# A change to a kernel

A Trainium2 kernel in Tile for eight cores. Each change is traced through the code before it is run; then its result is given, and at the end why.

## The inputs

From the reference program:

~~~python
kernel_name = 'mk_macaron_d2_jaxref_r8_83d8ac'
~~~

The reference program's inputs, by name, type and shape, before any split over the cores:

~~~text
L0_attn_x: bfloat16 [16, 512, 128]
L0_attn_Wq: bfloat16 [128, 128]
L0_attn_bq: bfloat16 [128]
L0_attn_Wk: bfloat16 [128, 128]
L0_attn_bk: bfloat16 [128]
L0_attn_Wv: bfloat16 [128, 128]
L0_attn_bv: bfloat16 [128]
L0_attn_Wo: bfloat16 [128, 128]
L0_attn_bo: bfloat16 [128]
L0_ffn_router_w: bfloat16 [128, 8]
L0_ffn_w1: bfloat16 [8, 128, 256]
L0_ffn_w3: bfloat16 [8, 128, 256]
L0_ffn_w2: bfloat16 [8, 256, 128]
L1_attn_ln_w: bfloat16 [128]
L1_attn_ln_b: bfloat16 [128]
L1_attn_W_qkv: bfloat16 [128, 384]
L1_attn_b_qkv: bfloat16 [384]
L1_attn_W_proj: bfloat16 [128, 128]
L1_attn_b_proj: bfloat16 [128]
L1_ffn_Wg: bfloat16 [128, 8]
L1_ffn_bg: bfloat16 [8]
L1_ffn_W1: bfloat16 [8, 128, 512]
L1_ffn_b1: bfloat16 [8, 512]
L1_ffn_W2: bfloat16 [8, 512, 128]
L1_ffn_b2: bfloat16 [8, 128]
~~~

## The kernel

This version passes the check below.

~~~python
import concourse.bass as bass
import concourse.tile as tile
from concourse import mybir
BF = mybir.dt.bfloat16
HF = mybir.dt.float16
F32 = mybir.dt.float32
AF = mybir.ActivationFunctionType
OP = mybir.AluOpType
AX = mybir.AxisListType
P = 128
NPE = 2
NB = 2
NT = 4
T = 512
E = 8
EPS = 1e-5
SCALE = 1.0 / (8.0 ** 0.5)
SHIFT1 = 30.0
def input_shard_spec():
    return {"L0_attn_x": (("core_a", "core_b", "hbm"), None, None)}
def kernel(tc, ins, outs):
    nc = tc.nc
    V, S, G, PE, SY = nc.vector, nc.scalar, nc.gpsimd, nc.tensor, nc.sync
    from contextlib import ExitStack
    ctx = ExitStack()
    with ctx:
        cp = ctx.enter_context(tc.sbuf_pool(name="consts", bufs=1))
        wk = ctx.enter_context(tc.sbuf_pool(name="work", bufs=3))
        sm = ctx.enter_context(tc.sbuf_pool(name="small", bufs=4))
        pp = ctx.enter_context(tc.sbuf_pool(name="probs", bufs=2))
        dp = ctx.enter_context(tc.tile_pool(name="scratch", bufs=2, space=bass.MemoryType.DRAM))
        ps = ctx.enter_context(tc.psum_pool(name="mm", bufs=4))
        py = ctx.enter_context(tc.psum_pool(name="y", bufs=2))
        pm = ctx.enter_context(tc.psum_pool(name="misc", bufs=2))
        xb = cp.tile([P, NB * NT, P], BF, name="xb")
        rw = cp.tile([P, E], BF, name="rw")
        w1 = cp.tile([P, E, 256], BF, name="w1")
        w3 = cp.tile([P, E, 256], BF, name="w3")
        w2 = cp.tile([P, E, 2, P], BF, name="w2")
        def ldx(b):
            SY.dma_start(out=xb[:, b * NT:(b + 1) * NT, :],
                         in_=ins["L0_attn_x"][b].rearrange("(p t) h -> p t h", t=NT))
        ldx(0)
        SY.dma_start(out=rw[:], in_=ins["L0_ffn_router_w"][:, :])
        for (a, z) in ((0, 2), (2, 8)):
            SY.dma_start(out=w1[:, a:z], in_=ins["L0_ffn_w1"][a:z].rearrange("e h f -> h e f"))
            SY.dma_start(out=w3[:, a:z], in_=ins["L0_ffn_w3"][a:z].rearrange("e h f -> h e f"))
            SY.dma_start(out=w2[:, a:z], in_=ins["L0_ffn_w2"][a:z].rearrange("e (f c) h -> f e c h", f=P))
            if a == 0:
                ldx(1)
        wraw = cp.tile([P, 4, P], BF, name="wraw")
        bcols = cp.tile([P, 8], BF, name="bcols")
        wqkv1 = cp.tile([P, 3 * P], BF, name="wqkv1")
        wproj1 = cp.tile([P, P], BF, name="wproj1")
        bob = cp.tile([P, 2, P], BF, name="bob")
        wg = cp.tile([P, E], BF, name="wg")
        bgb = cp.tile([P, E], BF, name="bgb")
        W1 = cp.tile([P, E, 512], BF, name="W1")
        b1r = cp.tile([E, T], BF, name="b1r")
        W2 = cp.tile([P, E, 4, P], BF, name="W2")
        def load_late():
            for a in range(0, E, 4):
                SY.dma_start(out=W1[:, a:a + 4], in_=ins["L1_ffn_W1"][a:a + 4].rearrange("e h f -> h e f"))
                SY.dma_start(out=W2[:, a:a + 4], in_=ins["L1_ffn_W2"][a:a + 4].rearrange("e (f c) h -> f e c h", f=P))
        b2 = cp.tile([E, P], BF, name="b2")
        def load_mid():
            for i, n in enumerate(("Wq", "Wk", "Wv", "Wo")):
                SY.dma_start(out=wraw[:, i, :], in_=ins["L0_attn_" + n][:, :])
            colsrc = [ins["L0_attn_bq"], ins["L0_attn_bk"], ins["L0_attn_bv"],
                      ins["L1_attn_b_qkv"][0:128], ins["L1_attn_b_qkv"][128:256], ins["L1_attn_b_qkv"][256:384],
                      ins["L1_attn_ln_w"], ins["L1_attn_ln_b"]]
            with nc.allow_non_contiguous_dma(reason="bias columns"):
                for i, s_ in enumerate(colsrc):
                    SY.dma_start(out=bcols[:, i:i + 1], in_=s_.rearrange("(p o) -> p o", o=1))
            SY.dma_start(out=wqkv1[:], in_=ins["L1_attn_W_qkv"][:, :])
            SY.dma_start(out=wproj1[:], in_=ins["L1_attn_W_proj"][:, :])
            SY.dma_start(out=bob[:, 0, :], in_=ins["L0_attn_bo"][:].partition_broadcast(P))
            SY.dma_start(out=bob[:, 1, :], in_=ins["L1_attn_b_proj"][:].partition_broadcast(P))
            SY.dma_start(out=wg[:], in_=ins["L1_ffn_Wg"][:, :])
            SY.dma_start(out=bgb[:], in_=ins["L1_ffn_bg"][:].partition_broadcast(P))
            SY.dma_start(out=b1r[:], in_=ins["L1_ffn_b1"][:, :])
            SY.dma_start(out=b2[:], in_=ins["L1_ffn_b2"][:, :])
        S.preload_act_table_set("silu_and_others")
        mhalf = cp.tile([P, 8], F32, name="mhalf")
        G.memset(mhalf[:], -0.5)
        ident = cp.tile([P, P], BF, name="ident")
        G.memset(ident[:], 0.0)
        G.affine_select(out=ident[:], in_=ident[:], compare_op=OP.not_equal, fill=1.0, base=0,
                        pattern=[[-1, P]], channel_multiplier=1)
        identh = cp.tile([P, P], HF, name="identh")
        V.tensor_copy(identh[:], ident[:])
        sel = cp.tile([E, E, P], BF, name="sel")
        G.memset(sel[:], 0.0)
        G.affine_select(out=sel[:], in_=sel[:], compare_op=OP.not_equal, fill=1.0, base=0,
                        pattern=[[-1, E], [0, P]], channel_multiplier=1)
        p0bufs = [cp.tile([P, 4, 4, 256], BF, name="p0_%d" % i) for i in range(2)]
        nshift = cp.tile([P, 1], F32, name="nshift")
        G.memset(nshift[:], -SHIFT1)
        def mm1(out, lhsT, rhs, start=True, stop=True, **kw):
            PE.matmul(out, lhsT, rhs, start=start, stop=stop, **kw)
        def stats(src, nm):
            st = sm.tile([P, NT, 6], F32, name="st")
            mv = sm.tile([P, NT, 2], F32, name="mv")
            for t in range(NT):
                V.bn_stats(st[:, t, :], src[:, t, :])
                V.bn_aggr(mv[:, t, :], st[:, t, :])
            ve = sm.tile([P, NT], F32, name="ve")
            V.tensor_scalar(ve[:], mv[:, :, 1], EPS, None, OP.add)
            rstd = sm.tile([P, NT], F32, name="rstd")
            G.tensor_tensor(rstd[:], ve[:], mhalf[:, 0:NT], OP.pow)
            return mv, rstd
        def normT(src, mv, rs, natural=False):
            xn = wk.tile([P, NT, P], HF, name="xn")
            tp = pm.tile([P, NT, P], HF, name="tp", tag="misc")
            xT = wk.tile([P, T], HF, name="xT")
            for t in range(NT):
                V.tensor_scalar(xn[:, t, :], src[:, t, :], mv[:, t, 0:1], rs[:, t:t + 1], OP.subtract, OP.mult)
                PE.transpose(tp[:, t, :], xn[:, t, :], identh[:])
            if natural:
                V.tensor_copy(xT[:].rearrange("h (p t) -> h t p", t=NT), tp[:])
            else:
                V.tensor_copy(xT[:], tp[:].rearrange("p t q -> p (t q)"))
            return xT
        def route(xT, wr, bias, eps):
            lp = pm.tile([P, NT, E], F32, name="lp", tag="misc")
            for t in range(NT):
                mm1(lp[:, t, :], xT[:, t * P:(t + 1) * P], wr[:])
            l = sm.tile([P, NT, E], F32, name="l")
            if bias is None:
                V.tensor_copy(l[:], lp[:])
            else:
                V.tensor_tensor(l[:], lp[:], bias[:].unsqueeze(1).to_broadcast([P, NT, E]), OP.add)
            m8 = sm.tile([P, NT, E], F32, name="m8")
            for t in range(NT):
                V.max(m8[:, t, :], l[:, t, :])
            d = sm.tile([P, NT, E], F32, name="d")
            V.tensor_tensor(d[:], l[:], m8[:, :, 0:1].to_broadcast([P, NT, E]), OP.subtract)
            th = sm.tile([P, NT, E], F32, name="th")
            S.activation(th[:], d[:], AF.Tanh, scale=0.5)
            msk = sm.tile([P, NT, E], F32, name="msk")
            V.tensor_tensor(msk[:], l[:], m8[:, :, 1:2].to_broadcast([P, NT, E]), OP.is_ge)
            den = sm.tile([P, NT, E], F32, name="den")
            V.tensor_scalar(den[:], th[:], -1.0, 1.0, OP.mult, OP.add)
            V.reciprocal(den[:], den[:])
            ex = sm.tile([P, NT, E], F32, name="ex")
            V.scalar_tensor_tensor(ex[:], th[:], 1.0, den[:], OP.add, OP.mult)
            em = sm.tile([P, NT, E], F32, name="em")
            V.tensor_tensor(em[:], ex[:], msk[:], OP.mult)
            s2 = sm.tile([P, NT], F32, name="s2")
            V.tensor_reduce(s2[:], em[:], AX.X, OP.add)
            if eps:
                s8 = sm.tile([P, NT], F32, name="s8")
                V.tensor_reduce(s8[:], ex[:], AX.X, OP.add)
                V.scalar_tensor_tensor(s2[:], s8[:], eps, s2[:], OP.mult, OP.add)
            r2 = sm.tile([P, NT], F32, name="r2")
            V.reciprocal(r2[:], s2[:])
            comb = sm.tile([P, NT, E], F32, name="comb")
            V.scalar_tensor_tensor(comb[:], em[:], 0.5, r2[:].unsqueeze(2).to_broadcast([P, NT, E]), OP.mult, OP.mult)
            cb = sm.tile([P, NT, E], HF, name="cb")
            V.tensor_copy(cb[:], comb[:])
            ctp = pm.tile([E, NT, P], HF, name="ctp", tag="misc")
            for t in range(NT):
                PE.transpose(ctp[:, t, :], cb[:, t, :], identh[:])
            cT = sm.tile([E, T], HF, name="cT")
            V.tensor_copy(cT[:], ctp[:].rearrange("p t q -> p (t q)"))
            return comb, cT
        def ffn0_pre(xin):
            mv, rs = stats(xin, "f0")
            xT = normT(xin, mv, rs)
            comb, cT = route(xT, rw, None, 0.0)
            cd = dp.tile([E, T], HF, name="cd")
            SY.dma_start(out=cd[:, :], in_=cT[:])
            cbc = wk.tile([P, E - NPE, T], HF, name="cbc", bufs=2)
            SY.dma_start(out=cbc[:], in_=cd[NPE:E, :].partition_broadcast(P))
            return xT, cT, cbc
        def ffn0(xin, xout, pre):
            xT, cT, cbc = pre
            y = py.tile([P, NT, P], F32, name="y", tag="y")
            for e in range(E):
                xw = wk.tile([P, T], HF, name="xw")
                if e < NPE:
                    bc = pm.tile([P, T], F32, name="bc", tag="misc")
                    mm1(bc[:], sel[:, e, :], cT[:])
                    V.tensor_tensor(xw[:], bc[:], xT[:], OP.mult)
                else:
                    G.tensor_tensor(xw[:], cbc[:, e - NPE, :], xT[:], OP.mult)
                for fc in range(2):
                    g = ps.tile([P, T], F32, name="g", tag="mm")
                    mm1(g[:], w1[:, e].rearrange("h (f c) -> h c f", c=2)[:, fc, :], xT[:])
                    u = ps.tile([P, T], F32, name="u", tag="mm")
                    mm1(u[:], w3[:, e].rearrange("h (f c) -> h c f", c=2)[:, fc, :], xw[:])
                    sg = wk.tile([P, T], HF, name="sg")
                    S.activation(sg[:], g[:], AF.Silu)
                    h = wk.tile([P, T], HF, name="h")
                    V.tensor_tensor(h[:], u[:], sg[:], OP.mult)
                    for t in range(NT):
                        mm1(y[:, t, :], h[:, t * P:(t + 1) * P], w2[:, e, fc, :],
                            start=(e == 0 and fc == 0 and t == 0), stop=(e == E - 1 and fc == 1),
                            skip_group_check=True)
            V.tensor_tensor(xout[:], y[:], xin[:], OP.add)
        def ffn1_pre(x):
            mv, rs = stats(x, "f1")
            xT = normT(x, mv, rs)
            comb, cT = route(xT, wg, bgb, 1e-8)
            yb = pm.tile([P, NT, P], F32, name="yb", tag="misc")
            for t in range(NT):
                mm1(yb[:, t, :], cT[:, t * P:(t + 1) * P], b2[:])
            V.tensor_tensor(x[:], yb[:], x[:], OP.add)
            return xT, comb
        def ffn1(x, pre, out_bf=None):
            xT, comb = pre
            for e in range(E):
                h = wk.tile([P, 4, T], HF, name="h1")
                for fc in range(4):
                    g = ps.tile([P, T], F32, name="g1", tag="mm")
                    mm1(g[:], W1[:, e].rearrange("h (f c) -> h c f", c=4)[:, fc, :], xT[:])
                    S.activation(h[:, fc, :], g[:], AF.Gelu_apprx_tanh, bias=b1c[:, e * 4 + fc:e * 4 + fc + 1])
                y = py.tile([P, NT, P], F32, name="y1", tag="y")
                for t in range(NT):
                    for fc in range(4):
                        mm1(y[:, t, :], h[:, fc, t * P:(t + 1) * P], W2[:, e, fc, :], start=fc == 0, stop=fc == 3)
                for t in range(NT):
                    dst = x if (out_bf is None or e < E - 1) else out_bf
                    V.scalar_tensor_tensor(dst[:, t, :], y[:, t, :], comb[:, t, e:e + 1], x[:, t, :], OP.mult, OP.add)
        def qkv(zT, wq, wk_, wv, L):
            QT = wk.tile([P, 4, T], HF, name="QT", bufs=2)
            KT = wk.tile([P, T], HF, name="KT", bufs=2)
            qa = wk.tile([P, T], HF, name="qa", bufs=2)
            p = pm.tile([P, T], F32, name="qp", tag="misc")
            mm1(p[:], wq[:], zT[:])
            V.tensor_scalar(qa[:], p[:], bt[:, 3 * L:3 * L + 1], None, OP.add)
            p = pm.tile([P, T], F32, name="kp", tag="misc")
            mm1(p[:], wk_[:], zT[:])
            V.tensor_scalar(KT[:], p[:], bt[:, 3 * L + 1:3 * L + 2], None, OP.add)
            for s in range(4):
                V.tensor_scalar(QT[:, s, :], qa[:], ms[:, s:s + 1], None, OP.mult)
            vp = pm.tile([P, NT, P], F32, name="vp", tag="misc")
            for t in range(NT):
                mm1(vp[:, t, :], zT[:, t * P:(t + 1) * P], wv)
            Vt = wk.tile([P, NT, 16, 9], HF, name="Vt", bufs=2)
            G.memset(Vt[:, :, :, 8:9], 1.0)
            V.tensor_copy(Vt[:, :, :, 0:8], vp[:].rearrange("p t (h d) -> p t h d", d=8))
            return QT, KT, Vt
        def finish_set(o, on, s):
            r = sm.tile([P, NT, 4], F32, name="r")
            V.reciprocal(r[:], o[:, :, :, 8])
            V.tensor_tensor(on[:, :, :, s, :], o[:, :, :, 0:8],
                            r[:].unsqueeze(3).to_broadcast([P, NT, 4, 8]), OP.mult)
        def proj(on, wo, x, natural=False):
            op_ = pm.tile([P, NT, P], HF, name="op", tag="misc")
            for t in range(NT):
                PE.transpose(op_[:, t, :], on[:, t].rearrange("p j s d -> p (j s d)"), identh[:])
            oT = wk.tile([P, T], HF, name="oT")
            V.tensor_copy(oT[:], op_[:].rearrange("p t q -> p (t q)"))
            y = py.tile([P, NT, P], F32, name="yo", tag="y")
            for t in range(NT):
                l = oT[:].rearrange("c (p t) -> c t p", t=NT)[:, t, :] if natural else oT[:, t * P:(t + 1) * P]
                mm1(y[:, t, :], l, wo)
            V.tensor_tensor(x[:], y[:], x[:], OP.add)
        def attn0_pre(x):
            mv, rs = stats(x, "a0")
            zT = normT(x, mv, rs, natural=True)
            G.tensor_tensor(x[:], x[:], bout[:, 0:1, :].to_broadcast([P, NT, P]), OP.add)
            return qkv(zT, wq0, wk0, wv0[:], 0)
        def attn0(x, pre):
            QT, KT, Vt = pre
            on = wk.tile([P, NT, 4, 4, 8], HF, name="on", bufs=2)
            for s in range(4):
                Pb = p0bufs[s % 2]
                for kp in range(2):
                    w2_ = 160 if kp == 0 else 128
                    for j in range(4):
                        g = ps.tile([P, T], F32, name="s0", tag="mm")
                        for kk, w_ in ((0, 160), (1, w2_)):
                            kt = kp * 2 + kk
                            mm1(g[:, kk * 160:kk * 160 + w_], KT[32 * j:32 * j + 32, kt * P:(kt + 1) * P],
                                QT[32 * j:32 * j + 32, s, kt * P:kt * P + w_])
                        if kp == 0:
                            S.activation(Pb[:, j, 0:2, 0:160], g[:, 0:320].rearrange("p (k q) -> p k q", q=160),
                                         AF.Exp, scale=SCALE)
                        else:
                            S.activation(Pb[:, j, 2, 0:160], g[:, 0:160], AF.Exp, scale=SCALE)
                            S.activation(Pb[:, j, 3, 0:128], g[:, 160:288], AF.Exp, scale=SCALE)
                    d2 = Pb[:, :, kp * 2:kp * 2 + 2, 0:160]
                    m2 = mask[:].unsqueeze(1).unsqueeze(1).to_broadcast([P, 4, 2, 160])
                    if kp == 0:
                        V.tensor_tensor(d2, d2, m2, OP.mult)
                    else:
                        for q in range(2):
                            d3 = Pb[:, 2 * q:2 * q + 2, 2:4, 0:160]
                            G.tensor_tensor(d3, d3, m2[:, 0:2], OP.mult)
                o = py.tile([P, NT, 4, 9], F32, name="o", tag="y")
                for j in range(4):
                    for qt in range(NT):
                        mm1(o[:, qt, j, :], Pb[:, j, qt, 0:128], Vt[:, qt, 4 * j + s, :], start=True, stop=qt == 0)
                        if qt:
                            mm1(o[:, qt, j, :], Pb[:, j, qt - 1, 128:256], Vt[:, qt - 1, 4 * j + s, :], start=False, stop=True)
                finish_set(o, on, s)
            proj(on, wo0[:], x, natural=True)
        def attn1_pre(x):
            mv, rs = stats(x, "a1")
            vz = sm.tile([P, NT], F32, name="vz")
            V.tensor_tensor(vz[:], rs[:], rs[:], OP.mult)
            V.tensor_tensor(vz[:], vz[:], mv[:, :, 1], OP.mult)
            V.tensor_scalar(vz[:], vz[:], EPS, None, OP.add)
            rs2 = sm.tile([P, NT], F32, name="rs2")
            G.tensor_tensor(rs2[:], vz[:], mhalf[:, 0:NT], OP.pow)
            r12 = sm.tile([P, NT], F32, name="r12")
            V.tensor_tensor(r12[:], rs2[:], rs[:], OP.mult)
            zT = normT(x, mv, r12)
            for t in range(NT):
                z = wk.tile([P, P], F32, name="z")
                V.tensor_scalar(z[:], x[:, t, :], mv[:, t, 0:1], rs[:, t:t + 1], OP.subtract, OP.mult)
                G.tensor_tensor(z[:], z[:], bout[:, 1, :], OP.add)
                G.tensor_tensor(x[:, t, :], x[:, t, :], z[:], OP.add)
            return qkv(zT, wq1, wk1, wv1[:], 1)
        def attn1(x, pre):
            QT, KT, Vt = pre
            on = wk.tile([P, NT, 4, 4, 8], HF, name="on", bufs=2)
            for s in range(4):
                Pb = pp.tile([P, 4, NT, T], BF, name="p1")
                for kt in range(NT):
                    for j in range(4):
                        g = ps.tile([P, T], F32, name="s1", tag="mm")
                        mm1(g[:], KT[32 * j:32 * j + 32, kt * P:(kt + 1) * P], QT[32 * j:32 * j + 32, s, :])
                        S.activation(Pb[:, j, kt, :], g[:], AF.Exp, bias=-SHIFT1, scale=SCALE)
                o = py.tile([P, NT, 4, 9], F32, name="o", tag="y")
                for j in range(4):
                    for qt in range(NT):
                        for kt in range(NT):
                            mm1(o[:, qt, j, :], Pb[:, j, kt, qt * P:(qt + 1) * P], Vt[:, kt, 4 * j + s, :],
                                start=kt == 0, stop=kt == NT - 1)
                finish_set(o, on, s)
            proj(on, wproj1[:], x)
        wq0 = cp.tile([P, P], BF, name="wq0")
        wk0 = cp.tile([P, P], BF, name="wk0")
        wq1 = cp.tile([P, P], HF, name="wq1")
        wk1 = cp.tile([P, P], HF, name="wk1")
        wv0 = cp.tile([P, P], BF, name="wv0")
        wo0 = cp.tile([P, P], BF, name="wo0")
        wv1 = cp.tile([P, P], HF, name="wv1")
        bc32 = cp.tile([P, 8], F32, name="bc32")
        bt = cp.tile([P, 6], F32, name="bt")
        btb = cp.tile([P, 6], BF, name="btb")
        bout = cp.tile([P, 2, P], F32, name="bout")
        b1c = cp.tile([P, 32], F32, name="b1c")
        ms = cp.tile([P, 4], F32, name="ms")
        mask = cp.tile([P, 160], BF, name="mask")
        def prep():
            G.memset(mask[:], 1.0)
            G.affine_select(out=mask[:], in_=mask[:], compare_op=OP.is_ge, fill=0.0, base=0,
                            pattern=[[1, 160]], channel_multiplier=-1)
            G.affine_select(out=mask[:], in_=mask[:], compare_op=OP.is_ge, fill=0.0, base=31,
                            pattern=[[-1, 160]], channel_multiplier=1)
            for t_ in p0bufs:
                G.memset(t_[:, :, :, 128:256], 0.0)
            V.tensor_reduce(ms[:], ident[:].rearrange("p (j s d) -> p s j d", s=4, d=8), AX.XY, OP.add)
            tpw = pm.tile([P, 4, P], BF, name="tpw", tag="misc")
            for i in range(4):
                PE.transpose(tpw[:, i, :], wraw[:, i, :], ident[:])
            for i, dst in ((0, wq0), (1, wk0), (2, wv0), (3, wo0)):
                V.tensor_copy(dst[:], tpw[:, i, :])
            V.tensor_copy(bc32[:], bcols[:])
            lb = pm.tile([P, 3], F32, name="lb", tag="misc")
            for i in range(3):
                mm1(lb[:, i:i + 1], wqkv1[:, i * P:(i + 1) * P], bcols[:, 7:8])
            V.tensor_tensor(bt[:, 3:6], lb[:], bc32[:, 3:6], OP.add)
            V.tensor_copy(bt[:, 0:3], bc32[:, 0:3])
            V.tensor_copy(btb[:], bt[:])
            for i, dst in ((0, wq1), (1, wk1), (2, wv1)):
                V.tensor_scalar(dst[:], wqkv1[:, i * P:(i + 1) * P], bc32[:, 6:7], None, OP.mult)
            po = pm.tile([P, 2, P], F32, name="po", tag="misc")
            mm1(po[:, 0, :], btb[:, 2:3].to_broadcast([P, P]), wo0[:])
            mm1(po[:, 1, :], btb[:, 5:6].to_broadcast([P, P]), wproj1[:])
            V.tensor_tensor(bout[:], po[:], bob[:], OP.add)
            pb1 = pm.tile([P, 4, E], BF, name="pb1", tag="misc")
            for c in range(4):
                PE.transpose(pb1[:, c, :], b1r[:].rearrange("e (f c) -> e c f", c=4)[:, c, :], ident[0:E, 0:E])
            V.tensor_copy(b1c[:].rearrange("p (e c) -> p c e", c=4), pb1[:])
        xs = [cp.tile([P, NT, P], F32, name="xs%d" % b) for b in range(NB)]
        ob = cp.tile([P, NB, NT, P], BF, name="ob")
        out = outs[0]
        def last(x, pre, b):
            ffn1(x, pre, ob[:, b])
            every = cp.tile([P, 8, NT * P], BF, name="every%d" % b)
            with tc.collective(replica_groups=[list(range(8))], shared_outs=[every[:]], sems=1) as cc:
                (recv,) = cc.sems
                cc.remote_dma_broadcast_einops(every[:], ob[:, b].rearrange("p t h -> p (t h)"), remote_sem=recv,
                                               repeat="R p f -> S p R f")
                cc.wait_inc(recv, 16, acquire=[every[:]])
            for r in range(0, 8, 2):
                SY.dma_start(out=out[:].rearrange("(r b) (p t) h -> b p r t h", b=NB, t=NT)[b, :, r:r + 2],
                             in_=every[:, r:r + 2, :].rearrange("p r (t h) -> p r t h", t=NT))
        xin = [xb[:, b * NT:(b + 1) * NT, :] for b in range(NB)]
        stages = [
            (lambda b: ffn0_pre(xin[b]), lambda b, p: ffn0(xin[b], xs[b], p)),
            (lambda b: attn0_pre(xs[b]), lambda b, p: attn0(xs[b], p)),
            (lambda b: ffn0_pre(xs[b]), lambda b, p: ffn0(xs[b], xs[b], p)),
            (lambda b: ffn1_pre(xs[b]), lambda b, p: ffn1(xs[b], p)),
            (lambda b: attn1_pre(xs[b]), lambda b, p: attn1(xs[b], p)),
            (lambda b: ffn1_pre(xs[b]), lambda b, p: last(xs[b], p, b)),
        ]
        pre = [stages[0][0](b) for b in range(NB)]
        load_mid()
        prep()
        for k in range(len(stages)):
            for b in range(NB):
                stages[k][1](b, pre[b])
                if k == 0 and b == 0:
                    load_late()
                if k + 1 < len(stages):
                    pre[b] = stages[k + 1][0](b)
~~~

## The check

Each version is built for the chip and then run in the instruction-level simulator with its race detector on. The run must end, and the outputs must be finite and agree with the reference within bounds. A version can fail by a data race, a semaphore race, a deadlock, NaN or inf, wrong values, a read of memory that it has not written, or a refusal by the build. The simulator fills memory that was never written with NaN and refuses most reads of bytes that still belong to an earlier tile. Tile gives a tile its slot at its first write; tiles of one tag take their slots in the order in which the code first writes them, while other ready work may be reordered; a deadlock over slots is found when the kernel is built. The race detector takes semaphore waits and drains, with what follows from them, as order. Queue order serves between TensorE's matmuls and transposes, except in the row-tile case below; on another engine it does not order a compute instruction's write after an earlier compute instruction's read, whatever the distance. It also counts as data races, when nothing orders them, two engines on one PSUM bank and 32-partition quadrant, reads included; two matmuls from different row tiles of one tiling mode into one bank and quadrant; and two Pool instructions in which different Q7 cores both read or both write the same 16 partitions, the cores being counted from each operand's start partition. A wait on an engine's compute instruction covers its earlier compute instructions. Most reads of SBUF or PSUM bytes last written under another tensor's name are refused, padding included.

## Change 1, to the kernel above

~~~diff
--- before.py
+++ after.py
@@ -8,7 +8,6 @@
 OP = mybir.AluOpType
 AX = mybir.AxisListType
 P = 128
-NPE = 2
 NB = 2
 NT = 4
 T = 512
@@ -27,9 +26,8 @@
         cp = ctx.enter_context(tc.sbuf_pool(name="consts", bufs=1))
         wk = ctx.enter_context(tc.sbuf_pool(name="work", bufs=3))
         sm = ctx.enter_context(tc.sbuf_pool(name="small", bufs=4))
-        pp = ctx.enter_context(tc.sbuf_pool(name="probs", bufs=2))
-        dp = ctx.enter_context(tc.tile_pool(name="scratch", bufs=2, space=bass.MemoryType.DRAM))
-        ps = ctx.enter_context(tc.psum_pool(name="mm", bufs=4))
+        pp = ctx.enter_context(tc.sbuf_pool(name="probs", bufs=4))
+        ps = ctx.enter_context(tc.psum_pool(name="mm", bufs=2))
         py = ctx.enter_context(tc.psum_pool(name="y", bufs=2))
         pm = ctx.enter_context(tc.psum_pool(name="misc", bufs=2))
         xb = cp.tile([P, NB * NT, P], BF, name="xb")
@@ -49,7 +47,7 @@
             if a == 0:
                 ldx(1)
         wraw = cp.tile([P, 4, P], BF, name="wraw")
-        bcols = cp.tile([P, 8], BF, name="bcols")
+        bcols = cp.tile([P, 6], BF, name="bcols")
         wqkv1 = cp.tile([P, 3 * P], BF, name="wqkv1")
         wproj1 = cp.tile([P, P], BF, name="wproj1")
         bob = cp.tile([P, 2, P], BF, name="bob")
@@ -66,8 +64,8 @@
         def load_mid():
             for i, n in enumerate(("Wq", "Wk", "Wv", "Wo")):
                 SY.dma_start(out=wraw[:, i, :], in_=ins["L0_attn_" + n][:, :])
-            colsrc = [ins["L0_attn_bq"], ins["L0_attn_bk"], ins["L0_attn_bv"],
-                      ins["L1_attn_b_qkv"][0:128], ins["L1_attn_b_qkv"][128:256], ins["L1_attn_b_qkv"][256:384],
+            colsrc = [ins["L0_attn_bq"], ins["L0_attn_bv"],
+                      ins["L1_attn_b_qkv"][0:128], ins["L1_attn_b_qkv"][256:384],
                       ins["L1_attn_ln_w"], ins["L1_attn_ln_b"]]
             with nc.allow_non_contiguous_dma(reason="bias columns"):
                 for i, s_ in enumerate(colsrc):
@@ -93,9 +91,8 @@
         G.memset(sel[:], 0.0)
         G.affine_select(out=sel[:], in_=sel[:], compare_op=OP.not_equal, fill=1.0, base=0,
                         pattern=[[-1, E], [0, P]], channel_multiplier=1)
-        p0bufs = [cp.tile([P, 4, 4, 256], BF, name="p0_%d" % i) for i in range(2)]
-        nshift = cp.tile([P, 1], F32, name="nshift")
-        G.memset(nshift[:], -SHIFT1)
+        onesz = cp.tile([P, 160], HF, name="onesz")
+        vz = [cp.tile([P, NT * 4, 160], HF, name="vz%d" % i) for i in range(NB)]
         def mm1(out, lhsT, rhs, start=True, stop=True, **kw):
             PE.matmul(out, lhsT, rhs, start=start, stop=stop, **kw)
         def stats(src, nm):
@@ -168,31 +165,24 @@
             mv, rs = stats(xin, "f0")
             xT = normT(xin, mv, rs)
             comb, cT = route(xT, rw, None, 0.0)
-            cd = dp.tile([E, T], HF, name="cd")
-            SY.dma_start(out=cd[:, :], in_=cT[:])
-            cbc = wk.tile([P, E - NPE, T], HF, name="cbc", bufs=2)
-            SY.dma_start(out=cbc[:], in_=cd[NPE:E, :].partition_broadcast(P))
-            return xT, cT, cbc
+            return xT, cT
         def ffn0(xin, xout, pre):
-            xT, cT, cbc = pre
+            xT, cT = pre
             y = py.tile([P, NT, P], F32, name="y", tag="y")
             for e in range(E):
                 xw = wk.tile([P, T], HF, name="xw")
-                if e < NPE:
-                    bc = pm.tile([P, T], F32, name="bc", tag="misc")
-                    mm1(bc[:], sel[:, e, :], cT[:])
-                    V.tensor_tensor(xw[:], bc[:], xT[:], OP.mult)
-                else:
-                    G.tensor_tensor(xw[:], cbc[:, e - NPE, :], xT[:], OP.mult)
+                bc = pm.tile([P, T], F32, name="bc", tag="misc")
+                mm1(bc[:], sel[:, e, :], cT[:])
+                (V if e < 2 else G).tensor_tensor(xw[:], bc[:], xT[:], OP.mult)
                 for fc in range(2):
-                    g = ps.tile([P, T], F32, name="g", tag="mm")
-                    mm1(g[:], w1[:, e].rearrange("h (f c) -> h c f", c=2)[:, fc, :], xT[:])
-                    u = ps.tile([P, T], F32, name="u", tag="mm")
-                    mm1(u[:], w3[:, e].rearrange("h (f c) -> h c f", c=2)[:, fc, :], xw[:])
+                    gu = ps.tile([P, 2, T], F32, name="gu", tag="mm")
+                    g, u = gu[:, 0, :], gu[:, 1, :]
+                    mm1(g, w1[:, e].rearrange("h (f c) -> h c f", c=2)[:, fc, :], xT[:])
+                    mm1(u, w3[:, e].rearrange("h (f c) -> h c f", c=2)[:, fc, :], xw[:])
                     sg = wk.tile([P, T], HF, name="sg")
-                    S.activation(sg[:], g[:], AF.Silu)
+                    S.activation(sg[:], g, AF.Silu)
                     h = wk.tile([P, T], HF, name="h")
-                    V.tensor_tensor(h[:], u[:], sg[:], OP.mult)
+                    V.tensor_tensor(h[:], u, sg[:], OP.mult)
                     for t in range(NT):
                         mm1(y[:, t, :], h[:, t * P:(t + 1) * P], w2[:, e, fc, :],
                             start=(e == 0 and fc == 0 and t == 0), stop=(e == E - 1 and fc == 1),
@@ -211,10 +201,12 @@
             xT, comb = pre
             for e in range(E):
                 h = wk.tile([P, 4, T], HF, name="h1")
-                for fc in range(4):
-                    g = ps.tile([P, T], F32, name="g1", tag="mm")
-                    mm1(g[:], W1[:, e].rearrange("h (f c) -> h c f", c=4)[:, fc, :], xT[:])
-                    S.activation(h[:, fc, :], g[:], AF.Gelu_apprx_tanh, bias=b1c[:, e * 4 + fc:e * 4 + fc + 1])
+                for fh in range(2):
+                    g = ps.tile([P, 2, T], F32, name="g1", tag="mm")
+                    for c in range(2):
+                        fc = fh * 2 + c
+                        mm1(g[:, c, :], W1[:, e].rearrange("h (f c) -> h c f", c=4)[:, fc, :], xT[:])
+                        S.activation(h[:, fc, :], g[:, c, :], AF.Gelu_apprx_tanh, bias=b1c[:, e * 4 + fc:e * 4 + fc + 1])
                 y = py.tile([P, NT, P], F32, name="y1", tag="y")
                 for t in range(NT):
                     for fc in range(4):
@@ -222,82 +214,88 @@
                 for t in range(NT):
                     dst = x if (out_bf is None or e < E - 1) else out_bf
                     V.scalar_tensor_tensor(dst[:, t, :], y[:, t, :], comb[:, t, e:e + 1], x[:, t, :], OP.mult, OP.add)
-        def qkv(zT, wq, wk_, wv, L):
+        def qkv(zT, wq, wk_, wv, L, b):
             QT = wk.tile([P, 4, T], HF, name="QT", bufs=2)
             KT = wk.tile([P, T], HF, name="KT", bufs=2)
             qa = wk.tile([P, T], HF, name="qa", bufs=2)
             p = pm.tile([P, T], F32, name="qp", tag="misc")
             mm1(p[:], wq[:], zT[:])
-            V.tensor_scalar(qa[:], p[:], bt[:, 3 * L:3 * L + 1], None, OP.add)
+            V.tensor_scalar(qa[:], p[:], bt[:, 2 * L:2 * L + 1], None, OP.add)
             p = pm.tile([P, T], F32, name="kp", tag="misc")
             mm1(p[:], wk_[:], zT[:])
-            V.tensor_scalar(KT[:], p[:], bt[:, 3 * L + 1:3 * L + 2], None, OP.add)
+            V.tensor_copy(KT[:], p[:])
             for s in range(4):
                 V.tensor_scalar(QT[:, s, :], qa[:], ms[:, s:s + 1], None, OP.mult)
             vp = pm.tile([P, NT, P], F32, name="vp", tag="misc")
             for t in range(NT):
                 mm1(vp[:, t, :], zT[:, t * P:(t + 1) * P], wv)
-            Vt = wk.tile([P, NT, 16, 9], HF, name="Vt", bufs=2)
-            G.memset(Vt[:, :, :, 8:9], 1.0)
-            V.tensor_copy(Vt[:, :, :, 0:8], vp[:].rearrange("p t (h d) -> p t h d", d=8))
-            return QT, KT, Vt
-        def finish_set(o, on, s):
-            r = sm.tile([P, NT, 4], F32, name="r")
-            V.reciprocal(r[:], o[:, :, :, 8])
-            V.tensor_tensor(on[:, :, :, s, :], o[:, :, :, 0:8],
-                            r[:].unsqueeze(3).to_broadcast([P, NT, 4, 8]), OP.mult)
-        def proj(on, wo, x, natural=False):
-            op_ = pm.tile([P, NT, P], HF, name="op", tag="misc")
-            for t in range(NT):
-                PE.transpose(op_[:, t, :], on[:, t].rearrange("p j s d -> p (j s d)"), identh[:])
-            oT = wk.tile([P, T], HF, name="oT")
-            V.tensor_copy(oT[:], op_[:].rearrange("p t q -> p (t q)"))
-            y = py.tile([P, NT, P], F32, name="yo", tag="y")
+            Vz = vz[b]
+            V.tensor_copy(Vz[:].rearrange("p t (s w) -> p (t s) w", w=40)[:, :, 0:8],
+                          vp[:].rearrange("p t (h d) -> p (t h) d", d=8))
+            return QT, KT, Vz
+        def av(O, Z, Vz, s, kt, rhs, cols, first, last):
+            for j in range(4):
+                r = slice(32 * j, 32 * j + 32)
+                mm1(O[r, cols], Vz[:, kt * 4 + j, 32 * s:32 * s + 32], rhs(j), start=first, stop=last,
+                    skip_group_check=True)
+            for j in range(4):
+                r = slice(32 * j, 32 * j + 32)
+                mm1(Z[r, cols], onesz[:, 32 * s:32 * s + 32], rhs(j), start=first, stop=last,
+                    skip_group_check=True)
+        def proj(O, Z, wo, x, natural=False):
+            r = wk.tile([P, T], F32, name="r", bufs=2)
+            V.reciprocal(r[:], Z[:])
+            oT = wk.tile([P, T], HF, name="oT", bufs=2)
+            V.tensor_tensor(oT[:], O[:], r[:], OP.mult)
+            y = pm.tile([P, NT, P], F32, name="yo", tag="misc")
             for t in range(NT):
                 l = oT[:].rearrange("c (p t) -> c t p", t=NT)[:, t, :] if natural else oT[:, t * P:(t + 1) * P]
                 mm1(y[:, t, :], l, wo)
             V.tensor_tensor(x[:], y[:], x[:], OP.add)
-        def attn0_pre(x):
+        def attn0_pre(x, b):
             mv, rs = stats(x, "a0")
             zT = normT(x, mv, rs, natural=True)
             G.tensor_tensor(x[:], x[:], bout[:, 0:1, :].to_broadcast([P, NT, P]), OP.add)
-            return qkv(zT, wq0, wk0, wv0[:], 0)
+            return qkv(zT, wq0, wk0, wv0[:], 0, b)
         def attn0(x, pre):
-            QT, KT, Vt = pre
-            on = wk.tile([P, NT, 4, 4, 8], HF, name="on", bufs=2)
+            QT, KT, Vz = pre
+            O = py.tile([P, T], F32, name="O", tag="y")
+            Z = py.tile([P, T], F32, name="Z", tag="y")
+            todo = []
             for s in range(4):
-                Pb = p0bufs[s % 2]
                 for kp in range(2):
+                    Pb = pp.tile([P, 4, 2, 160], BF, name="p0", tag="p0")
                     w2_ = 160 if kp == 0 else 128
-                    for j in range(4):
-                        g = ps.tile([P, T], F32, name="s0", tag="mm")
+                    for jj in range(2):
+                        g = ps.tile([P, 2, T], F32, name="s0", tag="mm")
                         for kk, w_ in ((0, 160), (1, w2_)):
                             kt = kp * 2 + kk
-                            mm1(g[:, kk * 160:kk * 160 + w_], KT[32 * j:32 * j + 32, kt * P:(kt + 1) * P],
-                                QT[32 * j:32 * j + 32, s, kt * P:kt * P + w_])
-                        if kp == 0:
-                            S.activation(Pb[:, j, 0:2, 0:160], g[:, 0:320].rearrange("p (k q) -> p k q", q=160),
-                                         AF.Exp, scale=SCALE)
-                        else:
-                            S.activation(Pb[:, j, 2, 0:160], g[:, 0:160], AF.Exp, scale=SCALE)
-                            S.activation(Pb[:, j, 3, 0:128], g[:, 160:288], AF.Exp, scale=SCALE)
-                    d2 = Pb[:, :, kp * 2:kp * 2 + 2, 0:160]
-                    m2 = mask[:].unsqueeze(1).unsqueeze(1).to_broadcast([P, 4, 2, 160])
+                            for c in range(2):
+                                r = slice(64 * jj + 32 * c, 64 * jj + 32 * c + 32)
+                                mm1(g[:, c, kk * 160:kk * 160 + w_], KT[r, kt * P:(kt + 1) * P],
+                                    QT[r, s, kt * P:kt * P + w_])
+                        w_ = 160 + w2_
+                        S.activation(Pb[:, 2 * jj:2 * jj + 2].rearrange("p j k q -> p j (k q)")[:, :, 0:w_],
+                                     g[:, :, 0:w_], AF.Exp, scale=SCALE)
                     if kp == 0:
-                        V.tensor_tensor(d2, d2, m2, OP.mult)
+                        V.tensor_tensor(Pb[:], Pb[:], mask[:].unsqueeze(1).unsqueeze(1).to_broadcast([P, 4, 2, 160]),
+                                        OP.mult)
                     else:
-                        for q in range(2):
-                            d3 = Pb[:, 2 * q:2 * q + 2, 2:4, 0:160]
-                            G.tensor_tensor(d3, d3, m2[:, 0:2], OP.mult)
-                o = py.tile([P, NT, 4, 9], F32, name="o", tag="y")
-                for j in range(4):
-                    for qt in range(NT):
-                        mm1(o[:, qt, j, :], Pb[:, j, qt, 0:128], Vt[:, qt, 4 * j + s, :], start=True, stop=qt == 0)
-                        if qt:
-                            mm1(o[:, qt, j, :], Pb[:, j, qt - 1, 128:256], Vt[:, qt - 1, 4 * j + s, :], start=False, stop=True)
-                finish_set(o, on, s)
-            proj(on, wo0[:], x, natural=True)
-        def attn1_pre(x):
+                        for kk, w_ in ((0, 160), (1, 128)):
+                            d = Pb[:, :, kk, 0:w_]
+                            V.tensor_tensor(d, d, mask[:, 0:w_].unsqueeze(1).to_broadcast([P, 4, w_]), OP.mult)
+                    def unit(s=s, kp=kp, Pb=Pb, w2_=w2_):
+                        for kk, w_ in ((0, 160), (1, w2_)):
+                            kt = kp * 2 + kk
+                            av(O, Z, Vz, s, kt, lambda j: Pb[:, j, kk, 0:w_], slice(kt * P, kt * P + w_),
+                               s == 0 and kt == 0, s == 3 and kt == 3)
+                    todo.append(unit)
+                    if len(todo) > 2:
+                        todo.pop(0)()
+            for u in todo:
+                u()
+            proj(O, Z, wo0[:], x, natural=True)
+        def attn1_pre(x, b):
             mv, rs = stats(x, "a1")
             vz = sm.tile([P, NT], F32, name="vz")
             V.tensor_tensor(vz[:], rs[:], rs[:], OP.mult)
@@ -313,25 +311,30 @@
                 V.tensor_scalar(z[:], x[:, t, :], mv[:, t, 0:1], rs[:, t:t + 1], OP.subtract, OP.mult)
                 G.tensor_tensor(z[:], z[:], bout[:, 1, :], OP.add)
                 G.tensor_tensor(x[:, t, :], x[:, t, :], z[:], OP.add)
-            return qkv(zT, wq1, wk1, wv1[:], 1)
+            return qkv(zT, wq1, wk1, wv1[:], 1, b)
         def attn1(x, pre):
-            QT, KT, Vt = pre
-            on = wk.tile([P, NT, 4, 4, 8], HF, name="on", bufs=2)
+            QT, KT, Vz = pre
+            O = py.tile([P, T], F32, name="O", tag="y")
+            Z = py.tile([P, T], F32, name="Z", tag="y")
+            todo = []
             for s in range(4):
-                Pb = pp.tile([P, 4, NT, T], BF, name="p1")
                 for kt in range(NT):
-                    for j in range(4):
-                        g = ps.tile([P, T], F32, name="s1", tag="mm")
-                        mm1(g[:], KT[32 * j:32 * j + 32, kt * P:(kt + 1) * P], QT[32 * j:32 * j + 32, s, :])
-                        S.activation(Pb[:, j, kt, :], g[:], AF.Exp, bias=-SHIFT1, scale=SCALE)
-                o = py.tile([P, NT, 4, 9], F32, name="o", tag="y")
-                for j in range(4):
-                    for qt in range(NT):
-                        for kt in range(NT):
-                            mm1(o[:, qt, j, :], Pb[:, j, kt, qt * P:(qt + 1) * P], Vt[:, kt, 4 * j + s, :],
-                                start=kt == 0, stop=kt == NT - 1)
-                finish_set(o, on, s)
-            proj(on, wproj1[:], x)
+                    Pb = pp.tile([P, 4, T], BF, name="p1", tag="p1")
+                    for jj in range(2):
+                        g = ps.tile([P, 2, T], F32, name="s1", tag="mm")
+                        for c in range(2):
+                            r = slice(64 * jj + 32 * c, 64 * jj + 32 * c + 32)
+                            mm1(g[:, c, :], KT[r, kt * P:(kt + 1) * P], QT[r, s, :])
+                        S.activation(Pb[:, 2 * jj:2 * jj + 2, :], g[:], AF.Exp, bias=-SHIFT1, scale=SCALE)
+                    def unit(s=s, kt=kt, Pb=Pb):
+                        av(O, Z, Vz, s, kt, lambda j: Pb[:, j, :], slice(0, T),
+                           s == 0 and kt == 0, s == 3 and kt == NT - 1)
+                    todo.append(unit)
+                    if len(todo) > 2:
+                        todo.pop(0)()
+            for u in todo:
+                u()
+            proj(O, Z, wproj1[:], x)
         wq0 = cp.tile([P, P], BF, name="wq0")
         wk0 = cp.tile([P, P], BF, name="wk0")
         wq1 = cp.tile([P, P], HF, name="wq1")
@@ -339,9 +342,9 @@
         wv0 = cp.tile([P, P], BF, name="wv0")
         wo0 = cp.tile([P, P], BF, name="wo0")
         wv1 = cp.tile([P, P], HF, name="wv1")
-        bc32 = cp.tile([P, 8], F32, name="bc32")
-        bt = cp.tile([P, 6], F32, name="bt")
-        btb = cp.tile([P, 6], BF, name="btb")
+        bc32 = cp.tile([P, 6], F32, name="bc32")
+        bt = cp.tile([P, 4], F32, name="bt")
+        btb = cp.tile([P, 4], BF, name="btb")
         bout = cp.tile([P, 2, P], F32, name="bout")
         b1c = cp.tile([P, 32], F32, name="b1c")
         ms = cp.tile([P, 4], F32, name="ms")
@@ -352,8 +355,10 @@
                             pattern=[[1, 160]], channel_multiplier=-1)
             G.affine_select(out=mask[:], in_=mask[:], compare_op=OP.is_ge, fill=0.0, base=31,
                             pattern=[[-1, 160]], channel_multiplier=1)
-            for t_ in p0bufs:
-                G.memset(t_[:, :, :, 128:256], 0.0)
+            G.memset(onesz[:], 0.0)
+            G.memset(onesz[:].rearrange("p (s w) -> p s w", w=40)[:, :, 0:8], 1.0)
+            for t_ in vz:
+                G.memset(t_[:], 0.0)
             V.tensor_reduce(ms[:], ident[:].rearrange("p (j s d) -> p s j d", s=4, d=8), AX.XY, OP.add)
             tpw = pm.tile([P, 4, P], BF, name="tpw", tag="misc")
             for i in range(4):
@@ -361,17 +366,17 @@
             for i, dst in ((0, wq0), (1, wk0), (2, wv0), (3, wo0)):
                 V.tensor_copy(dst[:], tpw[:, i, :])
             V.tensor_copy(bc32[:], bcols[:])
-            lb = pm.tile([P, 3], F32, name="lb", tag="misc")
-            for i in range(3):
-                mm1(lb[:, i:i + 1], wqkv1[:, i * P:(i + 1) * P], bcols[:, 7:8])
-            V.tensor_tensor(bt[:, 3:6], lb[:], bc32[:, 3:6], OP.add)
-            V.tensor_copy(bt[:, 0:3], bc32[:, 0:3])
+            lb = pm.tile([P, 2], F32, name="lb", tag="misc")
+            for i in range(2):
+                mm1(lb[:, i:i + 1], wqkv1[:, 2 * i * P:(2 * i + 1) * P], bcols[:, 5:6])
+            V.tensor_tensor(bt[:, 2:4], lb[:], bc32[:, 2:4], OP.add)
+            V.tensor_copy(bt[:, 0:2], bc32[:, 0:2])
             V.tensor_copy(btb[:], bt[:])
             for i, dst in ((0, wq1), (1, wk1), (2, wv1)):
-                V.tensor_scalar(dst[:], wqkv1[:, i * P:(i + 1) * P], bc32[:, 6:7], None, OP.mult)
+                V.tensor_scalar(dst[:], wqkv1[:, i * P:(i + 1) * P], bc32[:, 4:5], None, OP.mult)
             po = pm.tile([P, 2, P], F32, name="po", tag="misc")
-            mm1(po[:, 0, :], btb[:, 2:3].to_broadcast([P, P]), wo0[:])
-            mm1(po[:, 1, :], btb[:, 5:6].to_broadcast([P, P]), wproj1[:])
+            mm1(po[:, 0, :], btb[:, 1:2].to_broadcast([P, P]), wo0[:])
+            mm1(po[:, 1, :], btb[:, 3:4].to_broadcast([P, P]), wproj1[:])
             V.tensor_tensor(bout[:], po[:], bob[:], OP.add)
             pb1 = pm.tile([P, 4, E], BF, name="pb1", tag="misc")
             for c in range(4):
@@ -394,19 +399,19 @@
         xin = [xb[:, b * NT:(b + 1) * NT, :] for b in range(NB)]
         stages = [
             (lambda b: ffn0_pre(xin[b]), lambda b, p: ffn0(xin[b], xs[b], p)),
-            (lambda b: attn0_pre(xs[b]), lambda b, p: attn0(xs[b], p)),
+            (lambda b: attn0_pre(xs[b], b), lambda b, p: attn0(xs[b], p)),
             (lambda b: ffn0_pre(xs[b]), lambda b, p: ffn0(xs[b], xs[b], p)),
             (lambda b: ffn1_pre(xs[b]), lambda b, p: ffn1(xs[b], p)),
-            (lambda b: attn1_pre(xs[b]), lambda b, p: attn1(xs[b], p)),
+            (lambda b: attn1_pre(xs[b], b), lambda b, p: attn1(xs[b], p)),
             (lambda b: ffn1_pre(xs[b]), lambda b, p: last(xs[b], p, b)),
         ]
         pre = [stages[0][0](b) for b in range(NB)]
         load_mid()
-        prep()
         for k in range(len(stages)):
             for b in range(NB):
                 stages[k][1](b, pre[b])
                 if k == 0 and b == 0:
                     load_late()
+                    prep()
                 if k + 1 < len(stages):
                     pre[b] = stages[k + 1][0](b)
~~~

### Trace

1. Hunks in order.
- `NPE` is removed, and the DRAM pool `dp` is removed.
- `pp` goes from bufs 2 to 4, and `ps` from 4 to 2.
- `bcols` shrinks to 6 columns and `colsrc` drops both key biases.
- `p0bufs` and `nshift` go; `onesz` [P,160] and `vz` (two tiles [P,16,160]) come.
- `ffn0_pre` loses the DRAM broadcast. `ffn0` takes every `bc` from PSUM, and pairs `g`,`u` in one tile `gu`.
- `ffn1` pairs its gates in [P,2,T].
- `qkv` drops the key bias and fills `vz[b]`.
- `finish_set` goes; `av` accumulates into `O`,`Z` of tag `y`, and a new `proj` reads them, with `yo` now under `misc`.
- `attn0`/`attn1` are rewritten with delayed `unit`s.
- `bc32`, `bt`, `btb`, `lb` are reindexed. `prep` fills `onesz` and `vz`, and moves behind `load_late`.

2. PSUM space. `gu`, `g1`, `s0`, `s1` are 2*512*4 = 4096 bytes, two banks, times 2 bufs = 4 banks. `y` has 2, `misc` has 2. The sum is 8 of 8 banks, so the pools fit. Each of `gu[:, 0, :]` and `gu[:, 1, :]` is exactly one bank, so no matmul crosses a bank.

3. SBUF space. `p0` costs 4*2*160*2 = 2560 bytes times 4, and `p1` 4*512*2 = 4096 times 4: 26 KiB in place of two 16 KiB `p1` buffers. `p0bufs` (two of 8 KiB) and `cbc` leave, and `vz` adds 2*5120 bytes. The total falls.

4. Bias columns. The new order is bq 0, bv 1, q1 2, v1 3, ln_w 4, ln_b 5. `bt[:, 2 * L:2 * L + 1]` gives bq or q1. `lb` uses blocks `2 * i`, that is 0 (q) and 2 (v), with `bcols[:, 5:6]`. The scale is `bc32[:, 4:5]`. `btb` 1 and 3 feed `bout`. All agree. Does dropping the key bias change the result? It adds the same term to every key's score for a query, and the division by `Z` removes it.

5. The expert weighting in `ffn0`. The lines are `bc = pm.tile([P, T], F32, name="bc", tag="misc")`, `mm1(bc[:], sel[:, e, :], cT[:])` and `(V if e < 2 else G).tensor_tensor(xw[:], bc[:], xT[:], OP.mult)`. `pm` is a `psum_pool`, so `bc` lies in PSUM. At e=0 and e=1 the engine is `V`, which reads one PSUM input and one SBUF input, `xT`; that is legal. At e=2 the engine is `G`, which is `nc.gpsimd`, and its first operand `bc[:]` is in PSUM. The same holds for e=3 through e=7. Is there any path by which GpSimd may read that bank? The Trainium skill's page on PSUM says that GpSimd has no port to PSUM and that an instruction of it with a PSUM operand fails the verifier. The old code at e>=2 gave `G` the SBUF tile `cbc`; that is the tile this change removed. No copy of `bc` into SBUF stands between. This is an illegal operand, emitted in the first stage for b=0 on every trace.

6. Pairing of `g` and `u`. ACT reads `g` in bank 0 of the tile while PE writes `u` in bank 1. The banks differ, so no collision arises. In `ffn1`, `g[:, 0, :]` is read while bank 1 is written, likewise apart.

7. The value layout. `Vz` viewed with w=40 puts head (4j+s) of tile kt at row kt*4+j, columns 40s to 40s+8. `av` reads `32 * s:32 * s + 32`; for s=3 that is 96 to 128, with the data at 120 to 128, thus offset 24 = 8s. For s=1 the window is 32 to 64 and the data 40 to 48, offset 8. Only one slot of each window is nonzero, because the neighbours at 40(s±1) fall outside. `onesz` has the same shape. `prep` zeroes both before `qkv` writes `Vz`. The local `vz` in `attn1_pre` hides the list only there; `qkv` sees the outer name.

8. Accumulation in `O` and `Z`. Each j writes its own quadrant, partitions 32j to 32j+32. `start` is set only at s=0, kt=0, and clears the bank's bits in that quadrant. In `attn0`, kt=0 covers columns 0 to 160; kt=1 then starts at 128, adds on 128 to 160 and overwrites on 160 to 288, whose bits are clear. The last trip, kt=3, covers 384 to 512. All 512 columns are written. K is 128 here, so no two row tiles share a bank.

9. Scores. `KT[r]` with r of 32 rows makes row tiles; c=0 writes bank 0 of `s0` and c=1 bank 1, and kk repeats stay with the same c. Two row tiles never meet in one bank in one use of a slot; a later use waits for the activation that read it. For kp=1, w_ is 288, and `Pb` columns 128 to 160 of k=1 stay unwritten; the mask takes `mask[:, 0:128]` and `unit` reads 128. The late loop variables `kk`, `w_` in the lambda are used at once inside `av`.

10. Slots. `O` and `Z` hold both `y` slots; `yo` now goes to `misc`, and `proj` reads `Z` then `O`. Up to three `Pb` are live against 4 bufs, so no cycle forms. `V.tensor_tensor(oT[:], O[:], r[:], OP.mult)` has one PSUM input.

11. `prep` moved: its results are first used in `attn0_pre`, which follows at k=0, b=0. `ffn0` needs only `sel`, filled earlier.

12. Weighing. Arithmetic, layout, accumulation and slots close. The one fault is step 5: six of eight experts, in both `ffn0` stages, hand GpSimd a PSUM operand. It depends on no schedule and is met while the kernel is built, before any data moves. The forecast is a refusal by the build.

Verdict before the run: the build refuses it (chance of passing: 2 in 100).

### Result

The version was refused by the build.

~~~text
ValueError: I-381 (InstTensorTensor): ins[0], tensor 'bc_379', is in PSUM, which the Pool engine (nc.gpsimd) cannot read or write, and the compiler refuses it. Issue this instruction on nc.vector or nc.scalar, or give it a tensor in SBUF
~~~

## Trying a fix

Step 5 found this fault. `bc_379` is a `bc` tile of the `psum_pool` `pm`, and I-381, an InstTensorTensor, is the `xw` product that the choice `(V if e < 2 else G)` issues on `nc.gpsimd`; `ins[0]` is `bc[:]`. Issuing every expert's product on `V` supplies a legal reader without restoring `cbc`.

~~~diff
--- before.py
+++ after.py
@@ -174,5 +174,5 @@
                 bc = pm.tile([P, T], F32, name="bc", tag="misc")
                 mm1(bc[:], sel[:, e, :], cT[:])
-                (V if e < 2 else G).tensor_tensor(xw[:], bc[:], xT[:], OP.mult)
+                V.tensor_tensor(xw[:], bc[:], xT[:], OP.mult)
                 for fc in range(2):
                     gu = ps.tile([P, 2, T], F32, name="gu", tag="mm")
~~~

`V` may read one PSUM input beside the SBUF input `xT`, as it already does for e=0 and e=1. No other printed `G` instruction has a PSUM operand. Space stays at 8 of 8 banks, and each `bc` frees its `misc` slot after one read. What remains is the rewritten attention, which the refusal hid: partial-column accumulation in `O` and `Z`, and row tiles in `s0` and `s1`. Both recount cleanly, so a pass is likely. Chance of passing: 85 in 100.

The patched version passed the check.

The pass confirms step 5 and shows that, for the check, no second fault stood behind the refusal; the patched version was not run on a chip. The patch cures the fault, since `V` may read `bc`. It gives up the split of the expert products between VectorE and GpSimd. A ScalarE copy of `bc` into an SBUF tile before the `G` product would be another place to mend.

## Why change 1 failed

The rule comes from the message and from the Trainium skill's page on PSUM: GpSimd cannot access PSUM, and an operand there fails the verifier. In the first kernel the `G` branch read `cbc`, an SBUF tile loaded through the DRAM scratch `cd`; only the `V` branch read `bc`. The change removed `cbc` and kept the engine split.

On a chip. The build refuses this version, so no program exists and nothing reaches a chip.

The trace in hindsight. Step 5 decided it: it followed `bc` to `pm`, tested the engine for e=2 to e=7 and found no copy between. Step 12's count of six experts of eight holds.

Recounted: step 2 gives 4+2+2 = 8 banks; step 3 gives 4*2560 + 4*4096 = 26 KiB; step 7's window for s=3 is 96 to 128 with data at 120 to 128; step 8's columns end at 512.

The refusal itself tests nothing in steps 6 to 11. The patched version passed with those lines unchanged, so the check found no fault in the attention layout, the accumulation, the slots or the moved `prep`.

To carry over. When a change drops an SBUF staging copy and feeds a PSUM tile straight to an elementwise operation, check the engine chosen on every loop trip: a branch that gives the operation to GpSimd cannot take a PSUM operand.
